# A change to a kernel

A Trainium2 kernel in raw Bass. Each change is traced through the code before it is run; then its result is given, and at the end why.

## The inputs

From the reference program:

~~~python
kernel_name = 'mk_xattn_ffn_d4_seqx_r8_530e8c'
~~~

The reference program's inputs, by name, type and shape:

~~~text
x: float32 [4, 256, 256]
itok_BxS_13_99985: int32 [4, 256]
ctx_2048: float32 [4, 256, 256]
L0_ffn_w1: float32 [682, 256]
L0_ffn_w3: float32 [682, 256]
L0_ffn_w2: float32 [256, 682]
L1_xattn_w: float32 [256]
L1_xattn_u: float32 [256]
L1_ffn_gate_weight: float32 [64, 256]
L1_ffn_inv_mapping: int32 [8, 8]
L1_ffn_mask_up_W: float32 [8, 256, 8]
L1_ffn_gate_W: float32 [8, 176, 256]
L1_ffn_gate_qa: float32 [8, 8, 8, 256]
L1_ffn_gate_qb: float32 [8, 8, 176, 8]
L1_ffn_gate_scale: float32 [8, 176]
L1_ffn_up_W: float32 [8, 176, 256]
L1_ffn_up_qa: float32 [8, 8, 8, 256]
L1_ffn_up_qb: float32 [8, 8, 176, 8]
L1_ffn_up_scale: float32 [8, 176]
L1_ffn_down_W: float32 [8, 256, 176]
L1_ffn_down_qa: float32 [8, 8, 8, 176]
L1_ffn_down_qb: float32 [8, 8, 256, 8]
L1_ffn_down_scale: float32 [8, 256]
L1_ffn_sh_gate_W: float32 [352, 256]
L1_ffn_sh_up_W: float32 [352, 256]
L1_ffn_sh_down_W: float32 [256, 352]
L2_xattn_Wq: float32 [256, 256]
L2_xattn_bq: float32 [256]
L2_xattn_Wkv: float32 [256, 512]
L2_xattn_bkv: float32 [512]
L2_xattn_Wp: float32 [256, 256]
L2_xattn_bp: float32 [256]
L2_ffn_w1: float32 [704, 256]
L2_ffn_w2: float32 [704, 256]
L2_ffn_w3: float32 [256, 704]
L3_xattn_Wq: float32 [256, 256]
L3_xattn_Wg: float32 [256, 256]
L3_xattn_bg: float32 [256]
L3_xattn_Wkv: float32 [512, 256]
L3_xattn_Wo: float32 [256, 256]
L3_ffn_gate_w: float32 [1024, 256]
L3_ffn_up_w: float32 [1024, 256]
L3_ffn_down_w: float32 [256, 1024]
~~~

## The kernel

This version passes the check below. Parts that the changes do not touch are left out, as marked.

~~~python
from contextlib import ExitStack
import math
import concourse.bass as bass
from concourse import mybir
ALU = mybir.AluOpType
ACT = mybir.ActivationFunctionType
AX = mybir.AxisListType
F32 = mybir.dt.float32
BF16 = mybir.dt.bfloat16
I32 = mybir.dt.int32
I16 = mybir.dt.int16
F16 = mybir.dt.float16
F32R = mybir.dt.float32r
P = 128
D = 256
KC = D // P
# ... lines 17 to 37 left out
MX_MAX = 448.0
LN_EPS = 1e-5
ARENA = 158
# ... lines 41 to 46 stand in the diff
    H0 = a["L0_ffn_w1"].shape[0]
    H1 = a["L1_ffn_sh_gate_W"].shape[0]
    H2 = a["L2_ffn_w1"].shape[0]
    H3 = a["L3_ffn_gate_w"].shape[0]
    with ExitStack() as ctx:
# ... lines 52 to 79 left out
        def over_arena(words, at):
            name = f"arena_split{len(split_names)}"
            split_names.append(name)
# ... lines 83 to 86 left out
        class Cut:
            def __init__(self, kb):
                self.at = int(kb * 256)
            def __call__(self, shape, dt=F32, parts=P):
                n = 1
                for s in shape:
                    n *= s
                words = n if dt in (F32, I32, F32R) else (n + 1) // 2
                if dt == F32R:
                    self.at = -(-self.at // 8) * 8
                    words = -(-words // 8) * 8
                    v = over_arena(words, self.at)[0:parts, 0:n]
                else:
                    v = arena[0:parts, self.at:self.at + words]
                self.at += words
                assert self.at <= ARENA * 256, self.at / 256
                if dt not in (F32, F32R):
                    v = v.bitcast(dt)
                if len(shape) > 1:
                    names = "abcdef"[:len(shape)]
                    v = v.rearrange(f"p ({' '.join(names)}) -> p {' '.join(names)}",
                                    **{c: s for c, s in zip(names[1:], shape[1:])})
                return v
        c = Cut(0)
# ... lines 111 to 115 left out
        c = Cut(c.at / 256)
        w_l0 = [c([6, D]), c([6, D]), c([KC, H0])]
        wt_l0 = [c([KC, H0], F32R), c([KC, H0], F32R), c([6, D], F32R)]
# ... lines 119 to 124 stand in the diff
        assert c.at / 256 <= 34
        c = Cut(ARENA - 24 - 18)
        late_at = c.at / 256
        w_l2 = [c([6, D]), c([6, D]), c([KC, H2])]
# ... lines 129 to 131 left out
        c = Cut(75.5)
# ... lines 133 to 143 left out
        lx_kv_nat = Cut(-(-c.at // 8) / 32)([4, D])
# ... lines 145 to 150 left out
        tern_s.append(c([32]))
        assert c.at / 256 <= late_at
        lx_kv_t = Cut(75.5)([KC, 2 * D])
        lx_masked = Cut(14)([BATCH, KC, P])
        kv = Cut(79.5)([2, TT, KC, P + 1])
        lx_min = Cut(14)([TT // 2 * KC, P])
        c = Cut(45.0625)
        slots = []
        for _ in range(2):
            slots.append(dict(
                main=c([2, D]), rest=c([D]), qa=c([D]),
# ... lines 162 to 168 left out
        assert c.at / 256 <= 75.5
        tern_tmp2 = Cut(8)([6 * D])
        c = Cut(0)
        wk = dict(w=wku[:, 0, :], u=wku[:, 1, :], **{n: c([KC, 2, SEQ + 1]) for n in ("o", "p", "q")},
                  **{n: c([TH, KC, 2, SEQ]) for n in ("e1", "e2", "e3", "e4")})
        assert c.at / 256 <= 45.0625
        c = Cut(0)
        gate_rows = Cut(0)([2, TOK], F32R)
# ... lines 177 to 181 left out
        c.at = -(-c.at // 8) * 8
# ... lines 183 to 185 left out
        assert c.at / 256 <= 45.25
        c = Cut(0)
# ... lines 188 to 191 left out
        q_s = [c([HEADS, HALF], BF16) for _ in range(TH)]
        assert c.at / 256 <= 75.5
        q3 = [Cut(at)([4, HEADS, 8, HD], BF16) for at in (c.at / 256 - 16, 75.5)]
        c = Cut(92)
# ... lines 196 to 202 left out
        c2 = Cut(75.5)
# ... lines 204 to 206 left out
        assert c2.at / 256 <= 84.25
# ... lines 208 to 211 left out
        assert c2.at / 256 <= 92
        w16 = Cut(88)([6, D], BF16)
        wp2 = hid_buf[:, 1, :].rearrange("p (k n) -> p k n", k=KC)
        assert c.at / 256 <= late_at
        c2 = Cut(0)
        att_y = xc[:, :, :, :].rearrange("p h k t -> p (h k t)").bitcast(I16).rearrange("p (s t) -> p s t", t=TOK)
        att_yt = c2([8, TT, P], I16)
        assert c2.at / 256 <= k_end
        o_tok, o_t = q_tok, k_tok.rearrange("p a h b d -> p (a h b d)").rearrange("p (k t) -> p k t", k=KC)
        c = Cut(0)
        wt_l2 = [c([KC, H2], F32R), c([KC, H2], F32R), c([6, D], F32R)]
        lx_nat = [c([KC, D]), c([KC, D]), c([KC, D])]
        lx_t = [c([KC, D]), c([KC, D]), c([KC, D])]
        c3 = Cut(c.at / 256)
# ... lines 226 to 236 left out
        c = Cut(c3.at / 256)
        wt_l3 = [c([KC, H3]), c([KC, H3]), c([8, D])]
        assert c.at / 256 <= late_at
        c = Cut(0)
# ... lines 241 to 251 left out
        load = {n: sem("load_" + n) for n in ("ctx", "x", "tid", "l0", "l1", "mu", "moe0", "moe1",
                                               "l2w", "l2x", "l2", "l3x", "l3", "rows", "gate0", "gate1")}
        turned, evac_act, evac_dve = sem("turned"), sem("evac_act"), sem("evac_dve")
        weights_fixed = sem("weights_fixed")
# ... lines 256 to 276 left out
        pj_ready, pj_used, bias_split = (sem(n) for n in ("pj_ready", "pj_used", "bias_split"))
# ... lines 278 to 280 left out
        q_turned = [sem(f"q_turned_{t}") for t in ("first", "half", "rest")]
# ... lines 282 to 300 left out
        def down_bank(t):
            return {TT - 2: 7, TT - 1: 0}.get(t, 6)
        def turn_in(rows, nat, dst, wait, fixed):
            full = rows // P
            todo = [(r, 2) for r in range(0, full - 1, 2)]
            if full % 2:
                todo.append((full - 1, 1))
            todo = [(r * P, [P] * n) for r, n in todo]
            if rows % P:
                todo.append((full * P, [rows % P]))
            for r0, ws in todo:
                turns = [(P, w, k * 256 + j * P, nat[0:w, r0 // P + j, k * P:(k + 1) * P])
                         for k in range(KC) for j, w in enumerate(ws)]
                n = sum(ws)
                groups.append((turns, [(dst[:, :, r0:r0 + n], P, 0, 256, n)], wait, fixed))
        def turn_out(cols, nat, dst, wait, fixed):
            full = cols // P
            for c0 in range(0, full, 2):
                n = min(2, full - c0)
                turns = [(P, P, j * 256 + r * P, nat[:, r, (c0 + j) * P:(c0 + j + 1) * P])
                         for j in range(n) for r in range(KC)]
                groups.append((turns, [(dst[:, c0:c0 + n, :], P, 0, 256, 256)], wait, fixed))
            if cols % P:
                w = cols % P
                turns = [(w, P, r * P, nat[:, r, full * P:cols]) for r in range(KC)]
                groups.append((turns, [(dst[0:w, full:full + 1, :], w, 0, 256, 256)], wait, fixed))
        marks = {}
        def mark(name, f):
            first = len(groups)
            f()
            marks[name] = (first, len(groups))
        def halves(w):
            flat = w.rearrange("p a b -> p (a b)").bitcast(BF16)
            return flat[:, 0:6 * D], flat[:, 6 * D:12 * D]
# ... lines 335 to 342 stand in the diff
                    turns = [(P, P, j * P, nat[:, 4 * h + j, k * P:(k + 1) * P]) for j in range(4)]
                    groups.append((turns, [(dst[:, k, h * HALF:(h + 1) * HALF].unsqueeze(1), P, 0, 512, 512)],
                                   wait, 0))
        mark("x", lambda: tokens_turned(x_nat, x_t, (load["x"], 16)))
        mark("ctx", lambda: tokens_turned(ctx_nat, ctx_t, (load["ctx"], 16)))
        def three(ws, wts, h, wait, fixed):
# ... lines 349 to 355 stand in the diff
            turns = [(P, NE, k * NE, gw_nat[0:NE, k * P:(k + 1) * P]) for k in range(KC)]
            groups.append((turns, [(gw_t[:, :, :], P, 0, NE, NE)], (load["mu"], 16 * 6), 0))
            turns = [(NE, P, k * P, mu_nat[:, k, :, :].rearrange("p f k -> p (f k)")) for k in range(KC)]
            groups.append((turns, [(mu_t[0:NE, :].unsqueeze(1), NE, 0, 256, 256)], (load["mu"], 16 * 6), 0))
        mark("small", small)
# ... lines 361 to 364 left out
        mark("lx", lx)
        mark("l3", lambda: three(w_l3, wt_l3, H3, (mx_fixed, 12), 0))
        by_dve = [g % 2 == 1 and not marks["l1"][0] <= g < marks["small"][1] and g < marks["l3"][0] for g in range(len(groups))]
# ... lines 368 to 370 left out
        def evacuated(eng, upto):
            for g in (upto - 2, upto - 1):
                eng.wait_ge(*copied(g))
        def part_of(name, part):
            g0, g1 = marks[name]
            if part is None:
                return range(g0, g1)
            i, n = part
            return range(g0 + (g1 - g0) * i // n, g0 + (g1 - g0) * (i + 1) // n)
        def pe_turn(pe, name, part=None):
            for g in part_of(name, part):
                turns, _, wait, fixed = groups[g]
                if g >= 2:
                    pe.wait_ge(*copied(g - 2))
                if wait:
                    pe.wait_ge(*wait)
                if fixed:
                    pe.wait_ge(weights_fixed, fixed)
                for m, w, col, src in turns:
                    last = pe.transpose(ps[0:m, 6 + g % 2, col:col + w], src, ident[0:src.shape[0], 0:src.shape[0]])
                last.then_inc(turned, 1)
        def copy_out(eng, name, dve, part=None):
            for g in part_of(name, part):
                if by_dve[g] != dve:
                    continue
                eng.wait_ge(turned, g + 1)
                for dst, m, col, step, n in groups[g][1]:
                    k = dst.shape[1]
                    src = ps[0:m, 6 + g % 2, col:col + k * step].rearrange("p (k n) -> p k n", k=k)[:, :, 0:n]
                    if dve:
                        last = eng.tensor_copy(dst, src)
                    else:
                        last = eng.activation(dst, src, ACT.Copy)
                last.then_inc(evac_dve if dve else evac_act, 1)
        def std_ffn(name, wts, h):
            ch = chunks(h)
            return dict(name=name, n=len(ch), rows=[w for _, w in ch],
                        w1=lambda k, i: wts[0][:, k, ch[i][0]:ch[i][0] + ch[i][1]],
                        w3=lambda k, i: wts[1][:, k, ch[i][0]:ch[i][0] + ch[i][1]],
                        w2=lambda i, o: wts[2][0:ch[i][1], i, o * P:(o + 1) * P])
        def ffn_lag(s):
            return 2 if s["split"] else 1
        l0x = dict(name="l0x", n=4 * KC, rows=[P] * 4 * KC,
                   w1=lambda k, i: ctx_t[:, k, i * P:(i + 1) * P], w3=None,
                   w2=lambda i, o: ctx_t[:, i % KC, (i // KC) * SEQ + o * P:(i // KC) * SEQ + (o + 1) * P])
        l0 = std_ffn("l0", wt_l0, H0)
        l1 = std_ffn("l1", wt_l1, H1)
        l2 = std_ffn("l2", wt_l2, H2)
        unit = split_unit = 0
        for s in (l0x, l0, l1, l2):
# ... lines 421 to 425 left out
        LN = dict(l0x=0, l0=1, wkv=2, l1=3, l2x=4, l2=5, l3x=6, l3=7)
        def ln_bank(name, h):
# ... lines 428 to 431 left out
            return 4 if (name, h) in (("l0x", 0), ("l1", 0), ("l2", 0)) else 6
        def ln_row_bank(name, h):
            return 5 if (name, h) == ("l3", 0) else ln_bank(name, h) + 1
        INSIDE = dict(l0x=(("l0x", 1), ("l0", 0)), l0=(("l0", 1), ("wkv", 0)), l1=(None, None),
                      l2=(("l2", 1), ("l3x", 0)))
# ... lines 437 to 446 left out
        def wkv_part(h, k):
            kk = xn_t[:, k, tok(h)].rearrange("p (b s) -> p b s", b=2)
            W = {a: wk[a][:, h, k] for a in ("e1", "e2", "e3", "e4")}
# ... lines 450 to 452 left out
        def wkv_half(h):
            W = {a: wk[a][:, h].rearrange("p k b s -> p k (b s)") for a in ("e1", "e2", "e3", "e4")}
# ... lines 455 to 465 left out
        def row_copy(eng, tile, r, src, s):
            eng.dma_start(tile[r:r + src.shape[0]].bitcast(F32), src.bitcast(F32)).then_inc(s, 16)
        def load_gates(eng, f, part):
            done, tile = load[f"gate{f % 2}"], gate_rows[:, f % 2, :]
            for r in ((0, 2 * NK, 32, 32 + 2 * NK, 64), (NK, 32 + NK, 64 + NK))[part]:
                row_copy(eng, tile, r, gate_parts[f * NK:(f + 1) * NK, part, :], done)
            row_copy(eng, tile, 96 + part, gate_parts[NE + f:NE + f + 1, part, :], done)
# ... lines 473 to 501 left out
        def _(sp):
# ... lines 503 to 506 left out
            def rows_in(dst, src, s):
                full = src.shape[0] // P
                sp.dma_start(dst[:, 0:full, :], src[0:full * P, :].rearrange("(c p) d -> p c d", p=P)).then_inc(s, 16)
                if src.shape[0] % P:
                    sp.dma_start(dst[0:src.shape[0] % P, full, :], src[full * P:, :]).then_inc(s, 16)
            for w, n in zip(w_l0, ("L0_ffn_w1", "L0_ffn_w3", "L0_ffn_w2")):
                rows_in(w, a[n], load["l0"])
            for w, n in zip(w_l1, ("L1_ffn_sh_gate_W", "L1_ffn_sh_up_W", "L1_ffn_sh_down_W")):
# ... lines 515 to 525 left out
            for w, n in zip(w_l2, ("L2_ffn_w1", "L2_ffn_w2", "L2_ffn_w3")):
                rows_in(w, a[n], load["l2"])
            for w, n in zip(w_l3, ("L3_ffn_gate_w", "L3_ffn_up_w", "L3_ffn_down_w")):
                rows_in(w, a[n], load["l3"])
            def load_slot(f, s):
# ... lines 531 to 533 left out
                def go(dst, src, columns=False):
                    sp.dma_start(dst, src, allow_slow_non_contiguous=columns).then_inc(done, 16)
                for j, (w, qb, qa, sc) in enumerate((
# ... lines 537 to 540 left out
                    go(b["rest"][r0:r0 + REST], a[w][f1, P:INNER].rearrange("f p d -> p (f d)"))
# ... lines 542 to 552 left out
                go(b["dqa"][0:64, PACK:], dqa[:, 0:P])
                go(b["dqa"][0:64, 64:PACK], dqa[:, P:INNER])
                for i in range(KC):
# ... lines 556 to 561 stand in the diff
            def rows(tile, r, src, s):
                row_copy(sp, tile, r, src, s)
            sp.wait_ge(mu_split, 1)
            for f in range(NF):
                for o in range(KC):
                    for c_, part in enumerate((0, 0, 1)):
                        rows(mu_rows[:, f, :], 32 * o + NK * c_,
                             mu_parts[f * NK:(f + 1) * NK, part, o * P:(o + 1) * P], load["rows"])
# ... lines 570 to 572 left out
            for part in range(2):
                load_gates(sp, 1, part)
            for f in range(2, NF):
# ... lines 576 to 579 left out
                for part in range(2):
                    load_gates(sp, f, part)
                if f == 5:
# ... lines 583 to 585 left out
                        sp.dma_start(d, w.rearrange("(k p) n -> p k n", p=P)).then_inc(load["l2w"], 16)
                    sp.dma_start(bias_row[:, 0, :], bkv[0:D].unsqueeze(0)).then_inc(load["l2w"], 16)
                    sp.dma_start(bias_row[:, 1, :], a["L2_xattn_bq"].unsqueeze(0)).then_inc(load["l2w"], 16)
# ... lines 589 to 598 stand in the diff
                    sp.wait_ge(ln_var, 2 * LN["l2x"] + 1)
                for i in range(2 * h, 2 * h + 2):
                    sp.dma_start_transpose(k_s[:, :, i * P:(i + 1) * P], k3[:, i].rearrange("p h j c d -> p (h j c d)")
# ... lines 602 to 628 left out
            sp.wait_ge(x_ready, 2 * LN["l2"] + 2)
            for w, n in zip(lx_nat, ("L3_xattn_Wq", "L3_xattn_Wg", "L3_xattn_Wo")):
# ... lines 631 to 640 left out
        def _(pool):
            made = 0
            def step(ins):
                nonlocal made
                made += 1
                ins.then_inc(pool_step, 1)
                pool.wait_ge(pool_step, made)
# ... lines 648 to 653 left out
            pool.sem_inc(const_ready, 1)
# ... lines 655 to 668 left out
            pool.sem_inc(const_ready, 1)
            pool.wait_ge(x_ready, 2 * LN["wkv"] + 2)
            for b in slots:
                step(pool.memset(b["rest"], 0.0))
# ... lines 673 to 675 left out
            pool.sem_inc(slots_clear, 1)
            for i in range(12):
# ... lines 678 to 683 left out
                step(pool.tensor_tensor(v, v, qf, ALU.subtract))
# ... lines 685 to 690 left out
            step(pool.tensor_copy(bias_parts[0:1], bias_row))
            step(pool.tensor_tensor(bias_rest, bias_row, bias_parts[0:1], ALU.subtract))
            step(pool.tensor_copy(bias_mid, bias_rest))
# ... lines 694 to 710 stand in the diff
            pool.sem_inc(bias_split, 1)
            A = att_small
            for u in range(UNITS):
                t, i = divmod(u, HEADS)
# ... lines 715 to 718 left out
            pool.wait_ge(x_ready, 2 * LN["l2"] + 2)
# ... lines 720 to 730 left out
            def rounded_by(v, power):
                qf = power.rearrange("p (a b) -> p a b", b=MX_BLOCK)
                step(pool.tensor_tensor(v, v, qf, ALU.add))
                step(pool.tensor_tensor(v, v, qf, ALU.subtract))
# ... lines 735 to 748 left out
        def _(pe):
# ... lines 750 to 777 left out
            def ffn(s, between=None):
# ... lines 779 to 781 left out
                def down(h, i):
# ... lines 783 to 793 left out
                    for o in range(KC):
                        for part in hid:
                            last = mm(ps[:, 4 + o, :], s["w2"](i, o), part[0:r], i == 0 and part is hid[0],
                                      i == s["n"] - 1 and part is hid[-1])
                    last.then_inc(hid_used, 1)
                for h in range(TH):
# ... lines 800 to 807 left out
                    for i in range(s["n"]):
# ... lines 809 to 827 left out
                        if between:
                            between(h * s["n"] + i)
                for i in range(s["n"] - lag, s["n"]):
                    down(TH - 1, i)
            def ternary(n):
                pe.wait_ge(tern_part, n)
                if n == 1:
                    pe.wait_ge(xn_ready, 2)
                mm(ps[:, 7, 0:6], ones[:, :], tern_s[n - 1][:, 0:6], True, True).then_inc(tern_sum, 1)
            def sums(n, at):
                def go(i):
                    if i == at:
                        ternary(n)
                return go
            pe.wait_ge(const_ready, 1)
            pe_turn(pe, "x")
            ln_mean_of("l0x", 0)
            pe_turn(pe, "ctx")
            ln_var_of("l0x", 0)
# ... lines 847 to 854 stand in the diff
            ln_rows_of("wkv", 1)
            pe.wait_ge(xn_ready, 2 * LN["wkv"] + 2)
            pe_turn(pe, "l1", (0, 2))
            def turned(m, bank, col, src):
                n = src.shape[0]
                return pe.transpose(ps[0:m, bank, col:col + n], src, ident[0:n, 0:n])
            def turn_codes(f, s, second):
# ... lines 862 to 867 left out
                else:
                    for k in range(KC):
                        turned(P, 1, k * PACK, b["rest"][0:PACK, k * P:(k + 1) * P])
# ... lines 871 to 889 left out
            pe_turn(pe, "l1", (1, 2))
            pe_turn(pe, "small")
            evacuated(pe, marks["small"][1])
# ... lines 893 to 936 left out
            ffn(l1, norm_and_router)
# ... lines 938 to 1067 left out
            def keys(g):
                if g == 0:
                    pe.wait_ge(load["l2w"], 16 * 6)
                    pe.wait_ge(bias_split, 1)
# ... lines 1072 to 1095 left out
            for part in VALUE_PARTS[0:2]:
                value_part(*part)
            pe.wait_ge(pj_used, 4)
            ln_var_of("l2x", 1)
            for part in VALUE_PARTS[2:4]:
                value_part(*part)
# ... lines 1102 to 1166 left out
            ln_mean_of("l2", 0)
            pe.wait_ge(att_o_used, TT)
            pe.wait_ge(att_exp, UNITS)
            out_turned(1, (2, 3))
            ln_var_of("l2", 0)
            pe.wait_ge(ot_copied, 4)
# ... lines 1173 to 1179 stand in the diff
            ln_mean_of("l3x", 1)
            def batch(b):
                return slice(b * SEQ, (b + 1) * SEQ)
# ... lines 1183 to 1195 left out
            for b in range(BATCH):
# ... lines 1197 to 1209 left out
                if b:
                    pe_turn(pe, "l3", (b - 1, BATCH - 1))
# ... lines 1212 to 1223 left out
            evacuated(pe, marks["l3"][1])
            def tokens_turned_back(src, h, banks):
                for k in range(KC):
                    for j in range(4):
                        t = 4 * h + j
                        last = pe.transpose(ps[:, banks[k], j * P:(j + 1) * P], src[:, k, t * P:(t + 1) * P],
# ... lines 1230 to 1324 left out
        def _(act):
# ... lines 1326 to 1336 left out
            def ln_high(name, h):
                if name in SPLIT:
                    act.wait_ge(xn_ready, 2 * LN[name] + h + 1)
                    act.activation(xn_parts[name][0][:, :, tok(h)], xn_t[:, :, tok(h)], ACT.Copy).then_inc(xn_high, 1)
            def hidden_high(s, h, i):
# ... lines 1342 to 1345 left out
                act.activation(hid_parts[s["name"]][0:r, v % 3, 0, :], hid_buf[0:r, u % 2, :], ACT.Copy
                               ).then_inc(hid_high, 1)
            def ffn(s, func, scale=None, between=None):
                for h in range(TH):
                    at = ln_steps(s["n"], h)
                    norm = INSIDE[s["name"]][h]
                    for i in range(s["n"]):
                        u = s["u0"] + h * s["n"] + i
                        r = s["rows"][i]
                        act.wait_ge(hid_ready, u + 1)
                        if u >= 2:
                            act.wait_ge(gated, u - 1)
                        act.activation(act_buf[0:r, u % 2, :], ps[0:r, 2 * (u % 2), :], func,
                                       scale=1.0 if scale is None else scale[0:r, :]).then_inc(act_ready, 1)
                        if s["split"] and h * s["n"] + i:
                            hidden_high(s, *divmod(h * s["n"] + i - 1, s["n"]))
                        if between:
                            between(h * s["n"] + i)
                        if norm and i == at["sq"]:
                            ln_sq_of(*norm)
                        if norm and i == at["sd"]:
                            ln_sd_of(*norm)
                        if norm and i == at["parts"]:
                            ln_high(*norm)
                if s["split"]:
                    hidden_high(s, TH - 1, s["n"] - 1)
            act.wait_ge(const_ready, 1)
            copy_out(act, "x", False)
# ... lines 1374 to 1381 stand in the diff
                nonlocal passed
                passed += 1
                ins.then_inc(act_step, 1)
# ... lines 1385 to 1392 left out
            def weights(h):
                W, _, _ = wkv_half(h)
# ... lines 1395 to 1399 left out
            def inverse(h):
                W, _, _ = wkv_half(h)
# ... lines 1402 to 1410 left out
            copy_out(act, "l1", False, (0, 2))
# ... lines 1412 to 1417 left out
            copy_out(act, "l1", False, (1, 2))
            copy_out(act, "small", False)
            ln_sq_of("l1", 1)
            def norm_and_router(i):
# ... lines 1422 to 1426 left out
                if i == 4:
                    act.wait_ge(rt_wdt, 1)
                    act.activation(rt["wdT"][0:NE, :].rearrange("p (a b) -> p a b", a=2), ps[0:NE, 6:8, :], ACT.Copy
                                   ).then_inc(rt_wdt_sb, 1)
            ffn(l1, ACT.Silu, None, norm_and_router)
            def copy_first(f, s):
                b = slots[s]
                act.wait_ge(moe_turn_a, f * 2 + 1)
                act.activation(b["qaT"][:, 0, :], ps[:, 1, 0:256], ACT.Copy)
                act.activation(b["dqa_restT"][0:PACK], ps[0:PACK, 1, 320:384], ACT.Copy)
                act.activation(b["dqaT"], ps[:, 1, 256:320], ACT.Copy).then_inc(moe_ev_act, 1)
            def copy_second(f, s):
                b = slots[s]
                act.wait_ge(moe_turn_a, f * 2 + 2)
                act.activation(b["restT"][:, 0, :], ps[:, 1, 0:KC * PACK], ACT.Copy)
                act.activation(b["qbT"], ps[:, 1, 256:384], ACT.Copy)
                act.activation(b["qb_restT"], ps[:, 1, 384:384 + PACK], ACT.Copy).then_inc(moe_ev_act, 1)
            def key_values(t):
                act.wait_ge(lx_made, t + 1)
                act.activation(kv[:, :, t, :, 0:P],
                               ps[:, lx_bank(t), :].rearrange("p (j m n) -> p j m n", j=2, n=P), ACT.Copy).then_inc(lx_copied, 1)
# ... lines 1448 to 1456 left out
            act.activation(gate_parts[0:GATES, 0, :].rearrange("p (a b) -> p a b", a=2), ps[0:GATES, 6:8, :],
                           ACT.Copy).then_inc(rt_gates_sb, 1)
# ... lines 1459 to 1463 left out
            def weight_rows(n):
                act.wait_ge(moe_wrm, n + 1)
                act.activation(moe["wr"][:, n % 2, :], ps[:, 7, :], ACT.Copy).then_inc(moe_wr, 1)
            def scalar_rows(n):
                act.wait_ge(moe_srm, n + 1)
                act.activation(moe["sr"][:, n % 2, :], ps[:, 7, :], ACT.Copy).then_inc(moe_sr, 1)
            def x_high(n):
                act.wait_ge(moe_xe, n + 1)
                act.activation(moe["xe_parts"][:, n % 2, 0], moe["xe"], ACT.Copy).then_inc(moe_xh, 1)
            def unit(f, s, h, final):
                n = f * 2 + h
                act.wait_ge(moe_h, n * 3 + 1)
                act.activation(moe["s"][:, 0, :], ps[:, 2, :], ACT.Silu).then_inc(moe_s, 1)
                act.wait_ge(moe_h, n * 3 + 3)
                act.activation(moe["s"][64:PACK, 1, :], ps[0:REST, 4, :], ACT.Silu).then_inc(moe_s, 1)
# ... lines 1479 to 1497 left out
            def keys(g):
                act.wait_ge(pj_ready, g + 1)
                act.activation(k_tok[:, g, :, :, :].rearrange("p h j d -> p j h d"), ps[:, 7, :].rearrange(
                    "p (j h d) -> p j h d", j=2, d=HD), ACT.Copy).then_inc(pj_used, 1)
            def queries(g):
                act.wait_ge(pj_ready, 4 + g + 1)
                act.activation(q_tok[:, 2 * g:2 * g + 2, :].rearrange("p t c -> p (t c)"),
                               ps[:, (6 if g >= 2 else 0) + g % 2, :], ACT.Copy,
                               scale=1.0 / math.sqrt(HD)).then_inc(pj_used, 1)
            def key_copied(h, c_, ready, done):
                act.wait_ge(ready, h + 1)
                act.activation(key_part(h, c_), key_rows(h), ACT.Copy).then_inc(done, 1)
# ... lines 1510 to 1536 left out
            for o in range(KC):
                act.wait_ge(v_round, o + 1)
                act.activation(vn_t[:, o, :], v_t[:, o, :], ACT.Copy, bias=-ROUND).then_inc(vn_ready, 1)
# ... lines 1540 to 1549 left out
            def probs_copy(u):
# ... lines 1551 to 1553 left out
                act.activation(att_yt[:, u % 8].rearrange("p a b -> p (a b)"), ps[:, 7, :].bitcast(I16), ACT.Copy
                               ).then_inc(att_copied_act, 1)
            for u in range(UNITS + 4):
                if u < UNITS:
# ... lines 1558 to 1573 stand in the diff
            copy_out(act, "lx", False)
            ln_sq_of("l3x", 1)
            act.wait_ge(load["l3x"], 16 * 5)
            for b in range(BATCH):
# ... lines 1578 to 1590 left out
                if b:
                    copy_out(act, "l3", False, (b - 1, BATCH - 1))
                if b == 2:
                    ln_sq_of("l3", 0)
            def tokens_copied(n, dst, bank, done):
                h, k = n // 4, n % 2
                act.wait_ge(xt_turned, n + 1)
                act.activation(dst[:, 4 * h:4 * h + 4, k * P:(k + 1) * P],
                               ps[:, bank, :].rearrange("p (t d) -> p t d", t=4), ACT.Copy).then_inc(done, 1)
            def quantised_copied(n, bank):
                h, k = divmod(n, 2)
                act.wait_ge(xq_turned, n + 1)
                act.activation(xq_t[:, k, tok(h)], ps[:, bank, :], ACT.Copy).then_inc(xq_copied, 1)
# ... lines 1604 to 1611 left out
            def gate_act(t):
# ... lines 1613 to 1615 left out
                act.activation(h_act.rearrange("p (a b) -> p a b", a=2), ps[:, 0:2, :], ACT.Silu).then_inc(m_act, 1)
            def hidden_copied(t):
# ... lines 1618 to 1620 left out
                act.activation(hq_t[:, t % 2].rearrange("p a b -> p (a b)").rearrange("p (a b) -> p a b", a=2), ps[:, 4:6, :],
                               ACT.Copy).then_inc(m_htc, 1)
            def last_gate(c_):
                act.wait_ge(m_gu, 2 * TT - 1 + 2 * c_)
                act.wait_ge(m_mul, TT - 1)
                act.activation(h_act[:, 512 * c_:512 * c_ + 512], ps[:, c_, :], ACT.Silu).then_inc(m_act, 1)
            def last_copied(c_):
# ... lines 1628 to 1630 left out
                act.activation(hq_t[:, t % 2, 4 * c_:4 * c_ + 4, :].rearrange("p a b -> p (a b)"), ps[:, 4 + c_, :],
                               ACT.Copy).then_inc(m_htc, 1)
# ... lines 1633 to 1651 left out
        def _(dve):
            made = 0
            def step(ins):
                nonlocal made
                made += 1
                ins.then_inc(dve_step, 1)
                dve.wait_ge(dve_step, made)
            TS, TTN, STT = dve.tensor_scalar, dve.tensor_tensor, dve.scalar_tensor_tensor
            def b3(v, n):
                return v.unsqueeze(2).to_broadcast([P, v.shape[1], n])
            def ln_xc_of(name, h):
                dve.wait_ge(ln_mean, 2 * LN[name] + h + 1)
                b = ln_bank(name, h)
                TTN(xc[:, h], x_t[:, :, tok(h)], ps[:, b:b + 1, :].to_broadcast([P, KC, HALF]), ALU.subtract
# ... lines 1666 to 1679 left out
            def add_y(h, scalar=None):
# ... lines 1681 to 1683 left out
                return STT(x_t[:, :, tok(h)], y, scalar, x_t[:, :, tok(h)], ALU.mult, ALU.add)
            def ln_low(name, h):
                if name in SPLIT:
                    dve.wait_ge(xn_high, 2 * SPLIT[name] + h + 1)
                    high, low = xn_parts[name]
                    TTN(low[:, :, tok(h)], xn_t[:, :, tok(h)], high[:, :, tok(h)], ALU.subtract).then_inc(xn_low, 1)
            def hidden_low(s, h, i):
# ... lines 1691 to 1693 left out
                TTN(parts[0:r, v % 3, 1, :], hid_buf[0:r, u % 2, :], parts[0:r, v % 3, 0, :], ALU.subtract
                    ).then_inc(hid_low, 1)
            def ffn(s, gate, y_scale=None, between=None, lead=None):
                def summed(h):
                    dve.wait_ge(hid_used, s["u0"] + (h + 1) * s["n"])
                    add_y(h, y_scale).then_inc(x_ready, 1)
                for h in range(TH):
                    at = ln_steps(s["n"], h)
                    norm = INSIDE[s["name"]][h]
                    if lead:
                        lead(h)
                    for i in range(s["n"]):
                        u = s["u0"] + h * s["n"] + i
                        r = s["rows"][i]
                        dve.wait_ge(act_ready, u + 1)
                        if s["split"] and (h or i >= 2):
                            dve.wait_ge(hid_low, s["v0"] + h * s["n"] + i - 1)
                        elif u >= 2:
                            dve.wait_ge(hid_used, u - 1)
                        gate(h, i, r, act_buf[0:r, u % 2, :], ps[0:r, 2 * (u % 2), :], ps[0:r, 2 * (u % 2) + 1, :],
                             hid_buf[0:r, u % 2, :]).then_inc(gated, 1)
                        if s["split"] and h * s["n"] + i:
                            hidden_low(s, *divmod(h * s["n"] + i - 1, s["n"]))
                        if h and i == ffn_lag(s) - 1:
                            summed(h - 1)
                        if between:
                            between(h * s["n"] + i)
                        if norm and i == at["xc"]:
                            ln_xc_of(*norm)
                        if norm and i == at["diag"]:
                            ln_diag_of(*norm)
                        if norm and i == at["xn"]:
                            ln_xn_of(*norm)
                        if norm and i == at["parts"]:
                            ln_low(*norm)
# ... lines 1729 to 1736 stand in the diff
                def piece(i):
                    if i == 0:
                        dve.wait_ge(*wait)
                        step(dve.memset(st, 0.0))
                    if i < len(parts):
                        w, r, col = parts[i]
                        ins = dve.tensor_reduce(st[0:r, col:col + 1], w, AX.XY if len(w.shape) == 3 else AX.X,
                                                ALU.add, apply_absolute_value=True)
                        if i == len(parts) - 1:
                            ins.then_inc(tern_part, 1)
                        else:
                            step(ins)
                    if i == TERN_SUM + 1:
                        dve.wait_ge(tern_sum, n)
                        step(dve.tensor_reduce(st[:, 8:11], ps[:, 7, 0:6].rearrange("p (a b) -> p a b", b=2), AX.X,
                                               ALU.add))
                        if n == 2:
                            dve.sem_inc(tern_part, 1)
                        step(TS(st[:, 8:11], st[:, 8:11], 1.0 / (h * D), None, ALU.mult))
                        if n == 2:
                            step(TS(st[:, 8:11], st[:, 8:11], 1e-8, None, ALU.add))
# ... lines 1758 to 1763 stand in the diff
                        i_ = col // 2
                        t = tmp[0:r, 0:w.free_size() if callable(w.free_size) else w.free_size]
# ... lines 1766 to 1773 stand in the diff
                qf = power.rearrange("p (a b) -> p a b", b=MX_BLOCK)
                flat = v.rearrange("p a b -> p (a b)")
                step(dve.tensor_reduce(scale, v, AX.X, ALU.max, apply_absolute_value=True))
                step(TS(scale, scale, 1.0 / MX_MAX, 1e-30, ALU.mult, ALU.max))
                step(dve.reciprocal(back, scale))
                if between:
                    between()
# ... lines 1781 to 1787 left out
                last = TTN(v, v, qf, ALU.subtract)
# ... lines 1789 to 1792 left out
            copy_out(dve, "x", True)
            dve.wait_ge(evac_act, 2)
            dve.wait_ge(evac_dve, 2)
            dve.sem_inc(x_ready, 2)
            ln_xc_of("l0x", 0)
            copy_out(dve, "ctx", True)
            ln_diag_of("l0x", 0)
            ln_xn_of("l0x", 0)
# ... lines 1801 to 1804 left out
            step(TTN(tok_mask[:, 1, :], ge_mask[:, 0, :], ge_mask[:, 1, :], ALU.subtract))
            step(TTN(tok_mask[:, 2, :], ge_mask[:, 1, :], ge_mask[:, 2, :], ALU.subtract))
            step(dve.tensor_copy(tok_mask[:, 3, :], ge_mask[:, 2, :]))
# ... lines 1808 to 1815 stand in the diff
            def mx_scales(i):
                v = w_l3_all[:, 2 * i:2 * i + 2, :].rearrange("p a b -> p (a b)").rearrange("p (a b) -> p a b", b=MX_BLOCK)
                step(dve.tensor_reduce(mx_sc[:, 0, 16 * i:16 * i + 16], v, AX.X, ALU.max, apply_absolute_value=True))
# ... lines 1819 to 1821 left out
            ffn(l0, gate_l0, between=mx_scales)
            def maxima(n):
# ... lines 1824 to 1830 left out
                STT(W["e1"], o0, w, kk, ALU.add, ALU.subtract).then_inc(wk_d, 1)
                STT(W["e3"], kk, u, o0, ALU.add, ALU.subtract).then_inc(wk_g, 1)
# ... lines 1833 to 1852 left out
            def quotient(h):
# ... lines 1854 to 1857 left out
                step(STT(W["e3"], W["e4"], 2.0, W["e3"], ALU.subtract, ALU.mult))
                TTN(x_t[:, :, tok(h)], x_t[:, :, tok(h)], W["e3"], ALU.subtract).then_inc(x_ready, 1)
# ... lines 1860 to 1894 left out
            def copy_first_main(f, s):
# ... lines 1896 to 1899 left out
                TTN(b["mainT"][:, 1, :], ps[:, 3, :], b["mainT"][:, 0, :], ALU.subtract)
            def copy_first_codes(f, s):
                b = slots[s]
                dve.wait_ge(moe_ev_act, f * 2 + 1)
                TTN(b["qaT"][:, 1, :], ps[:, 1, 0:256], b["qaT"][:, 0, :], ALU.subtract).then_inc(moe_ev_dve, 1)
# ... lines 1905 to 1909 left out
            def copy_second_codes(f, s):
                b = slots[s]
                dve.wait_ge(moe_ev_act, f * 2 + 2)
                TTN(b["restT"][:, 1, :], ps[:, 1, 0:KC * PACK], b["restT"][:, 0, :], ALU.subtract
# ... lines 1914 to 1916 left out
            dve.wait_ge(*copied(marks["small"][1] - 1))
# ... lines 1918 to 1922 left out
            TTN(mu_parts[g, 1], mu_t[g], mu_parts[g, 0], ALU.subtract).then_inc(mu_split, 1)
# ... lines 1924 to 1934 left out
            def norm_and_router(i):
# ... lines 1936 to 1939 left out
                if i == 2:
# ... lines 1941 to 1944 left out
                    dve.sem_inc(exp_in, 1)
# ... lines 1946 to 1955 left out
            def chosen():
# ... lines 1957 to 1961 left out
                STT(R["wd"], R["mr"][:, :, 0:NE], -2.0, R["sc"][:, :, 0:NE], ALU.is_equal, ALU.mult).then_inc(rt_wd, 1)
# ... lines 1963 to 1971 left out
            dve.sem_inc(exp_in, 1)
# ... lines 1973 to 1983 left out
            TTN(gate_parts[0:GATES, 1, :].rearrange("p (a b) -> p a b", a=2), ps[0:GATES, 6:8, :],
                gate_parts[0:GATES, 0, :].rearrange("p (a b) -> p a b", a=2), ALU.subtract).then_inc(gate_split, 1)
# ... lines 1986 to 1990 left out
            def x_low(n):
                dve.wait_ge(moe_xh, n + 1)
                parts = moe["xe_parts"]
                TTN(parts[:, n % 2, 1], moe["xe"], parts[:, n % 2, 0], ALU.subtract).then_inc(moe_xl, 1)
# ... lines 1995 to 2019 left out
            def key_rounded(h):
                v = key_rows(h)
                step(TS(v, v, ROUND, ROUND, ALU.add, ALU.subtract))
                TTN(v, v, b3(A["sk"][:, 4 * HEADS * h:4 * HEADS * (h + 1)], HD), ALU.mult).then_inc(k_round, 1)
            def key_rest(h, c_, ready, done):
                v = key_rows(h)
                dve.wait_ge(ready, h + 1)
                TTN(key_part(h, 2) if c_ else v, v, key_part(h, c_), ALU.subtract).then_inc(done, 1)
            def query_piece(h, i):
                if h == 1 and i == 2:
                    dve.wait_ge(load["l2"], 16 * 8)
# ... lines 2031 to 2035 left out
                if i == 2:
                    o = q3[h].rearrange("p t h c d -> p (t h) c d")
                    step(TS(o[:, :, 0, :], v, ROUND, ROUND, ALU.add, ALU.subtract))
# ... lines 2039 to 2045 left out
            def key_features(h):
                dve.wait_ge(lx_exp_r, h + 1)
                v = lx_keys_of(h)
                STT(v, v, 0.0, lx_min, ALU.max, ALU.add).then_inc(lx_keys, 1)
# ... lines 2050 to 2058 left out
            def unit(f, s, h, final):
# ... lines 2060 to 2113 left out
                for i in TERN2.get(n, ()):
                    tern2(i)
# ... lines 2116 to 2119 left out
                    fold_scales(f + 2, s)
            dve.wait_ge(x_ready, 2 * LN["l1"] + 4)
            dve.sem_inc(moe_x, 1)
# ... lines 2123 to 2129 stand in the diff
            x_low(0)
            weighted_codes(0)
            corrected(1)
# ... lines 2133 to 2172 left out
            def out_added(h, banks):
                for o in range(KC):
                    dve.wait_ge(att_done, 2 * h + o + 1)
                    last = STT(x_t[:, o, tok(h)], ps[:, banks[o], :], A["bpp"][:, o:o + 1], x_t[:, o, tok(h)],
# ... lines 2177 to 2180 left out
            def tile_out(t):
# ... lines 2182 to 2184 left out
                STT(o_tok[:, t, :].rearrange("p (h d) -> p h d", d=HD),
# ... lines 2186 to 2198 left out
            ln_xc_of("l2", 0)
            out_copied(1, (2, 3))
            ln_diag_of("l2", 0)
            ln_xn_of("l2", 0)
            ln_low("l2", 0)
            out_added(1, (6, 7))
            ffn(l2, gate_std)
            copy_out(dve, "lx", True)
# ... lines 2207 to 2213 left out
            def query_features(b):
# ... lines 2215 to 2217 left out
                STT(lx_q[:, b % 2], ps[:, 0, :].rearrange("p (k t) -> p k t", k=KC), 0.0, lx_qmin[:, b % 2], ALU.max,
# ... lines 2219 to 2222 left out
            for b in range(BATCH):
# ... lines 2224 to 2246 left out
                if b % 2:
                    dve.wait_ge(lx_x, b + 1)
                    dve.sem_inc(x_ready, 1)
# ... lines 2250 to 2254 left out
            tokens_quantised(0, between=lambda: ln_xc_of("l3", 1)).then_inc(xq_ready, 1)
# ... lines 2256 to 2322 left out
~~~

## The check

Each version is built for the chip and then run in the instruction-level simulator with its race detector on. The run must end, and the outputs must be finite and agree with the reference within bounds. A version can fail by a data race, a semaphore race, a deadlock, NaN or inf, wrong values, a read of memory that it has not written, or a refusal by the build. The simulator fills memory that was never written with NaN and refuses most reads of bytes that still belong to an earlier tile.

## Change 1, to the kernel above

~~~diff
--- before.py
+++ after.py
@@ -41,6 +41,7 @@
 SPLIT = dict(l0=0, l2=1)
 TERN_SUM = 6
 TERN_UNIT = 9
+TERN_COPIED = 12
 def chunks(n):
     return [(a, min(P, n - a)) for a in range(0, n, P)]
 def build(nc, a, out, stop=None):
@@ -119,6 +120,10 @@
         tern_tmp = c([6 * D])
         tern_s = [c([32])]
         assert c.at / 256 <= 75
+        c = Cut(0)
+        ternary_16 = {"l0": [c([6 * D], BF16) for _ in range(3)]}
+        ternary_back = {"l0": [c([6 * D], BF16) for _ in range(3)]}
+        assert c.at / 256 <= 20
         c = Cut(0)
         xn_parts = {"l0": [c([KC, TOK], F32R) for _ in range(2)]}
         hid_parts = {"l0": c([3, 2, HALF], F32R)}
@@ -335,8 +340,8 @@
         w2_16, w3_16 = halves(w_l2[0])
         w1_back, w2_back = halves(w_l2[1])
         w3_back = w_l2[2].rearrange("p a b -> p (a b)").bitcast(BF16)[:, 0:6 * D]
-        ternary_16 = [w16.rearrange("p a b -> p (a b)"), w2_16, w3_16]
-        ternary_back = [w1_back, w2_back, w3_back]
+        ternary_16["l2"] = [w16.rearrange("p a b -> p (a b)"), w2_16, w3_16]
+        ternary_back["l2"] = [w1_back, w2_back, w3_back]
         def tokens_turned(nat, dst, wait):
             for h in range(TH):
                 for k in range(KC):
@@ -349,7 +354,6 @@
             turn_in(h, ws[0], wts[0], wait, fixed)
             turn_in(h, ws[1], wts[1], wait, fixed)
             turn_out(h, ws[2], wts[2], wait, fixed)
-        mark("l0", lambda: three(w_l0, wt_l0, H0, None, 1))
         mark("l1", lambda: three(w_l1, wt_l1, H1, (load["l1"], 16 * 5), 0))
         def small():
             turn_in(2 * D, lx_kv_nat, lx_kv_t, (load["l3x"], 16), 0)
@@ -556,6 +560,11 @@
                     go(b["d"][:, i, 0:64].rearrange("p (k r) -> p k r", k=NK),
                        a["L1_ffn_down_qb"][f1, :, i * P:(i + 1) * P, :].rearrange("f k p r -> p (f k) r"))
                 go(b["s_down"], a["L1_ffn_down_scale"][f1].rearrange("f (c p) -> p (f c)", p=P), True)
+            def ternary_turned(name, first):
+                for src, dst, at in zip(ternary_16[name], ternary_back[name], (first, first, first + 1)):
+                    sp.wait_ge(weights_fixed, at)
+                    sp.dma_start_transpose(dst.rearrange("p (a b) -> p a b", b=P), src).then_inc(load[name], 16)
+            ternary_turned("l0", 1)
             sp.wait_ge(slots_clear, 1)
             load_slot(0, 0)
             load_slot(1, 1)
@@ -589,10 +598,8 @@
                     for j, b in enumerate((bkv[D:2 * D], a["L2_xattn_bp"])):
                         sp.dma_start(out_bias[:, j, :], b.rearrange("(k p) -> p k", p=P),
                                      allow_slow_non_contiguous=True).then_inc(load["l2w"], 16)
+            ternary_turned("l2", 4)
             sp.wait_ge(bias_split, 2)
-            for src, dst in zip(ternary_16, ternary_back):
-                sp.dma_start_transpose(dst.rearrange("p (a b) -> p a b", b=P), src).then_inc(load["l2"], 16)
-            sp.wait_ge(bias_split, 3)
             for h in range(TH):
                 sp.wait_ge(k_split, h + 1)
                 if h == 0:
@@ -694,17 +701,6 @@
             step(pool.tensor_copy(bias_parts[32:33], bias_rest))
             step(pool.tensor_tensor(bias_rest, bias_rest, bias_mid, ALU.subtract))
             step(pool.tensor_copy(bias_parts[64:65], bias_rest))
-            pool.sem_inc(bias_split, 1)
-            pool.wait_ge(weights_fixed, 2)
-            full = H2 // P
-            for w, o in zip(w_l2[0:2], ternary_16[0:2]):
-                o = o.rearrange("p (a b) -> p a b", b=D)
-                step(pool.tensor_copy(o[:, 0:full], w[:, 0:full]))
-                step(pool.tensor_copy(o[0:H2 % P, full], w[0:H2 % P, full]))
-                step(pool.memset(o[H2 % P:P, full], 0.0))
-            o = ternary_16[2].rearrange("p (k n) -> p k n", k=KC)
-            step(pool.memset(o[:, :, H2:], 0.0))
-            step(pool.tensor_copy(o[:, :, 0:H2], w_l2[2]))
             pool.sem_inc(bias_split, 1)
             pool.wait_ge(moe_srm, 2 * NF)
             step(pool.memset(k3[:, :, :, :, 3, :].rearrange("p i h j d -> p (i h j) d"), 0.0))
@@ -847,8 +843,7 @@
             ln_rows_of("l0x", 0)
             evacuated(pe, marks["ctx"][1])
             ffn(l0x, sums(1, TERN_SUM))
-            pe_turn(pe, "l0")
-            evacuated(pe, marks["l0"][1])
+            pe.wait_ge(weights_fixed, 3)
             ffn(l0)
             ln_mean_of("wkv", 1)
             ln_var_of("wkv", 1)
@@ -1173,7 +1168,7 @@
             out_projected(1, 0, 6)
             ln_rows_of("l2", 0)
             out_projected(1, 1, 7)
-            pe.wait_ge(weights_fixed, 3)
+            pe.wait_ge(weights_fixed, 6)
             ffn(l2)
             pe_turn(pe, "lx")
             evacuated(pe, marks["lx"][1])
@@ -1374,8 +1369,20 @@
             ln_sq_of("l0x", 0)
             copy_out(act, "ctx", False)
             ln_sd_of("l0x", 0)
-            ffn(l0x, ACT.Silu)
-            copy_out(act, "l0", False)
+            def ternary_copied(name, wts, h, i):
+                full, src, dst = h // P, ternary_back[name][i], wts[i]
+                act.wait_ge(load[name], 16 * (8 if i == 2 else 7))
+                if i == 2:
+                    act.activation(dst.rearrange("p c (k j) -> p c k j", j=P),
+                                   src.rearrange("p (k c j) -> p c k j", k=KC, j=P), ACT.Copy).then_inc(weights_fixed, 1)
+                else:
+                    v = src.rearrange("p (r k j) -> p k r j", k=KC, j=P)
+                    act.activation(dst[:, :, 0:full * P].rearrange("p k (r j) -> p k r j", j=P), v[:, :, 0:full], ACT.Copy)
+                    act.activation(dst[:, :, full * P:], v[:, :, full, 0:h % P], ACT.Copy)
+            def first_ternary(i):
+                if TERN_COPIED <= i < TERN_COPIED + 3:
+                    ternary_copied("l0", wt_l0, H0, i - TERN_COPIED)
+            ffn(l0x, ACT.Silu, between=first_ternary)
             ffn(l0, ACT.Silu, tern_s[0][:, 8:9])
             passed = 0
             def then(ins):
@@ -1558,16 +1565,11 @@
                     exponentials(u)
                 if u >= 4 and copied_by_act(u - 4):
                     probs_copy(u - 4)
-            act.wait_ge(load["l2"], 16 * 8)
             act.wait_ge(att_v, UNITS)
-            full = H2 // P
-            for dst, src in zip(wt_l2[0:2], ternary_back[0:2]):
-                v = src.rearrange("p (r k j) -> p k r j", k=KC, j=P)
-                act.activation(dst[:, :, 0:full * P].rearrange("p k (r j) -> p k r j", j=P), v[:, :, 0:full], ACT.Copy)
-                act.activation(dst[:, :, full * P:], v[:, :, full, 0:H2 % P], ACT.Copy)
+            for i in range(2):
+                ternary_copied("l2", wt_l2, H2, i)
             ln_sq_of("l2", 0)
-            act.activation(wt_l2[2].rearrange("p c (k j) -> p c k j", j=P),
-                           ternary_back[2].rearrange("p (k c j) -> p c k j", k=KC, j=P), ACT.Copy).then_inc(weights_fixed, 1)
+            ternary_copied("l2", wt_l2, H2, 2)
             ln_sd_of("l2", 0)
             ln_high("l2", 0)
             ffn(l2, ACT.Sigmoid)
@@ -1729,8 +1731,12 @@
                 if s["split"]:
                     hidden_low(s, TH - 1, s["n"] - 1)
                 summed(TH - 1)
-            def ternary(ws, h, st, tmp, wait, n):
+            def ternary(ws, outs, h, st, tmp, wait, n):
                 full = h // P
+                o = [v.rearrange("p (a b) -> p a b", b=D) for v in outs[0:2]]
+                o.append(outs[2].rearrange("p (k n) -> p k n", k=KC))
+                into = [o[i][:, 0:full, :] for i in range(2)] + [o[i][0:h % P, full, :] for i in range(2)] + [o[2][:, :, 0:h]]
+                rest = {TERN_SUM + 1: o[0][:, full, :], TERN_SUM + 2: o[1][:, full, :], TERN_SUM + 4: o[2][:, :, h:]}
                 parts = [(ws[i][:, 0:full, :], P, 2 * i) for i in range(2)]
                 parts += [(ws[i][0:h % P, full, :], h % P, 2 * i + 1) for i in range(2)]
                 parts += [(ws[2], P, 4)]
@@ -1758,6 +1764,8 @@
                         step(TS(st[:, 12:15], st[:, 8:11], 0.5, None, ALU.mult))
                         step(TS(st[:, 16:19], st[:, 8:11], -0.5, None, ALU.mult))
                         step(TTN(st[:, 20:21], st[:, 9:10], st[:, 10:11], ALU.mult))
+                    if i in rest:
+                        step(dve.memset(rest[i], 0.0))
                     at = {TERN_SUM + 1: [0], TERN_SUM + 2: [1], TERN_SUM + 3: [2, 3], TERN_SUM + 4: [4]}
                     for j in at.get(i, []):
                         w, r, col = parts[j]
@@ -1766,8 +1774,8 @@
                         if len(w.shape) == 3:
                             t = t.rearrange("p (a b) -> p a b", a=w.shape[1])
                         step(TS(t, w, st[0:r, 16 + i_:17 + i_], None, ALU.is_lt))
-                        step(STT(w, w, st[0:r, 12 + i_:13 + i_], t, ALU.is_gt, ALU.subtract))
-                    if i == TERN_SUM + 4:
+                        step(STT(into[j], w, st[0:r, 12 + i_:13 + i_], t, ALU.is_gt, ALU.subtract))
+                    if i in (TERN_SUM + 3, TERN_SUM + 4):
                         dve.sem_inc(weights_fixed, 1)
                 return piece
             def mx_quant(v, power, scale, back, n, step, scaled=True, rounded=True, between=None):
@@ -1808,8 +1816,7 @@
             def gate_l0x(h, i, r, s, ga, up, hid):
                 step(TTN(hid, ga, s, ALU.mult))
                 return TTN(hid, hid, tok_mask[:, i // KC, tok(h)], ALU.mult)
-            ffn(l0x, gate_l0x, between=ternary(w_l0, H0, tern_s[0], tern_tmp, (load["l0"], 16 * 5), 1))
-            copy_out(dve, "l0", True)
+            ffn(l0x, gate_l0x, between=ternary(w_l0, ternary_16["l0"], H0, tern_s[0], tern_tmp, (load["l0"], 16 * 5), 1))
             def gate_l0(h, i, r, s, ga, up, hid):
                 return STT(hid, up, tern_s[0][0:r, 20:21], s, ALU.mult, ALU.mult)
             dve.wait_ge(load["l3"], 16 * 3)
@@ -2123,7 +2130,7 @@
             copy_second_main(0, 0)
             copy_second_codes(0, 0)
             fold_scales(1, 1)
-            tern2 = ternary(w_l2, H2, tern_s[1], tern_tmp2, (load["l2"], 16 * 5), 2)
+            tern2 = ternary(w_l2, ternary_16["l2"], H2, tern_s[1], tern_tmp2, (load["l2"], 16 * 5), 2)
             TERN2 = {4: (0,), 5: (1,), 6: (2, 3), 7: (4,), TERN_UNIT: (TERN_SUM + 1,), 11: (TERN_SUM + 2,),
                      12: (TERN_SUM + 3,), 13: (TERN_SUM + 4,)}
             corrected(0)
~~~

### Trace

1. The hunks in order.
 - `TERN_COPIED = 12`.
 - `ternary_16["l0"]` and `ternary_back["l0"]` at Cut(0), six bf16 tiles of 6*D.
 - The l2 entries become dictionary items.
 - `mark("l0")` is removed, so group numbers change (banks 6 and 7, `turned`, `evac_*`).
 - SP gets `ternary_turned("l0", 1)` and `ternary_turned("l2", 4)`, on `weights_fixed` and `load[name]`. The old three transposes and one `bias_split` wait go.
 - Pool loses its copies, one `bias_split` increment and the wait on `weights_fixed` 2.
 - PE waits `weights_fixed` 3 before l0 and 6 before l2.
 - ACT gets `ternary_copied`, inside l0x at indices 12 to 14 and around the l2 norm.
 - DVE's `ternary` takes `outs`, writes bf16 there, clears the padding and increments `weights_fixed` twice.
 - The l0 `copy_out` on DVE goes, and the two calls of `ternary` pass `outs`.

2. Space at Cut(0). Each tile is 1536 * 2 = 3072 bytes, so six are 18 KiB, under the assert of 20. `ternary_16["l0"]` is 0 to 9 KiB and `ternary_back["l0"]` is 9 to 18 KiB. `w_l0` starts after lines 111-115, which are left out. The x and ctx turns that use the first buffers are evacuated before PE starts `ffn(l0x)`. DVE reaches piece 7 only after `act_ready` for unit 7, so the turned inputs are dead by then. What else stands at 16 to 18 KiB is not printed.

3. Do the l0 writes overtake the next users? `xn_parts["l0"]` covers 0 to 16 KiB. ACT writes its high part in `ln_high("l0", 0)` in l0x's second half. The copies run at h=1, i=4, 5, 6 and come before the norm steps of the same i. `at["parts"]` is in left-out code. If it is 6 or later, ACT's strict FIFO puts the reads first, and `ln_low` waits `xn_high`. `hid_parts` from 16 KiB is written only in l0.

4. DVE pieces. Piece 7 clears `o[0][:, full]` and writes part 0. Piece 8 clears `o[1][:, full]` and writes part 1. Piece 9 writes the remainders 2 and 3 over the cleared rows, then increments. Piece 10 clears `o[2][:, :, h:]`, writes part 4 and increments. `into[j]` has the shape of `parts[j]` in all five cases. The values are -1, 0 and 1, exact in bf16. Each operation is in `step`, which waits for its completion before `dve.sem_inc`.

5. The l2 alias: `w2_16` and `w3_16` are halves of `w_l2[0]`. Does writing `w2_16` at piece 8 destroy source still needed? It is the first 3072 bytes of `w_l2[0]`. With full = 5 those are words 0 to 767, chunks 0 to 2, consumed at piece 7. The remainder is chunk 5, words 1280 to 1535, inside `w3_16`. It is read at piece 9, before piece 10 writes `w3_16`. The transposes into `w_l2[1]` wait 4, after piece 9. The one into `w_l2[2]` waits 5, after piece 10. This closes.

6. `weights_fixed`. l0: DVE makes 1 and 2, and ACT's third copy makes 3. ACT's increment follows `load["l0"]` at 128, hence the third transpose, hence value 2. l2: 4, 5, 6 by the same chain. PE's waits for 3 and 6 match. No other increment of it is printed.

7. `bias_split`. Pool's first increment now follows `bias_parts`, meeting PE's wait for 1. The next follows the `k3` memset, meeting SP's wait for 2. The counts agree.

8. The Pool wait that was removed. `tern_tmp2` is at 8 to 14 KiB. `att_yt` occupies 16 KiB from Cut(0) below `k_end`, which suggests that `k3` lies there. The memset now waits only `moe_srm` at 2*NF, where before `weights_fixed` 2 also covered DVE's last use of the temporary. Does `moe_srm` follow the last tern piece, in unit 13? That depends on NF, the place of `k3` and PE's unit code, all left out. It stays open.

9. Losing `evacuated(l0)` on PE: can l0's down write banks 4 and 5 before l0x's last `add_y` has read them? `down(0, 0)` needs l0's hidden parts. DVE makes the low ones after `summed(TH - 1)` in its own queue, so the hidden chain orders it. The l1 groups use `copied(g - 2)`, derived from the new list, and bank parity follows g in both writer and reader.

10. The load semaphore on l0. Five loads bring it to 80, and DVE waits for 80 before piece 0, so these are done before any transpose. SP then runs:
 - transpose A after `weights_fixed` 1, `.then_inc(load[name], 16)`;
 - transpose B after the same 1;
 - transpose C after 2.
 A and B read `ternary_16[0]` and `[1]`; C reads `[2]`. All three add 16 to the same semaphore.
 ACT runs `act.wait_ge(load[name], 16 * (8 if i == 2 else 7))`. For i = 0 and 1 the value is 112 = 80 + 32, meant as A and B landed.

11. Is C kept from issuing until ACT has passed 112? SP's only wait before C is `weights_fixed` 2, which DVE gives at piece 10. ACT waits at index 12. Nothing from ACT feeds SP there. C can be issued while A or B is in flight. Then A and C, or B and C, or partial increments of all three, can reach 112.

12. Does one queue order them? The Trainium skill's page "DMA: Bandwidth & Descriptors" says that completion is not FIFO per issuing engine. It warns that with two DMAs in flight on one semaphore, a wait for the earlier one's count can be filled by the later one's engines. So ACT at i = 0 may read `ternary_back["l0"][0]` before A has landed, and at i = 1 `[1]` before B. The wait for 128 at i = 2 needs all three, but comes after both copies.

13. Older uses differ. `load["l2"]` at 80 is waited before any transpose is issued, and the old ACT code waited 128, the full sum, before the first copy. `load["l3x"]` at 16 has its later four loads behind `x_ready`. In the printed code the wait at 7 is new in kind.

14. The l2 call has the same waits: A and B after 4, C after 5, and ACT's at 112. For l2 ACT first waits `att_v` at UNITS, which is late in time but is not shown to follow the transposes.

15. Weighing. The arithmetic, aliases and phase counts hold. The fault met first is the wait for `16 * 7` on `load["l0"]`, which the increment of the third transpose can help meet. The missing order exists on every schedule, though stale data would appear only on some. The detector should name it as a semaphore race before any wrong value. The open `k3` and `tern_tmp2` question ranks second, as a data race. A pass remains possible if the simulator treats transposes of one SP queue as completing in order.

Verdict before the run: it fails with a semaphore race (chance of passing: 30 in 100).

### Result

The version failed with a semaphore race.

~~~text
SemaphoreRace: Activation (I-5662) waits for semaphore $107 load_l0 >= 112, which can be met by SP (I-81) (incremented it to 96), SP (I-83) (incremented it to 112) and also by SP (I-83) (incremented it to 112), SP (I-85) (incremented it to 128): on hardware the wait may pass after either.
~~~

## Trying a fix

Steps 10 to 14 found this: Activation's wait for `load_l0` >= 112 can count SP (I-85), the third transpose, in place of earlier increments. `ternary_copied` must wait for the complete 128. That one line mends l0 and keeps the three transposes unblocked by ACT.

~~~diff
--- before.py
+++ after.py
@@ -1372,5 +1372,5 @@
             def ternary_copied(name, wts, h, i):
                 full, src, dst = h // P, ternary_back[name][i], wts[i]
-                act.wait_ge(load[name], 16 * (8 if i == 2 else 7))
+                act.wait_ge(load[name], 16 * 8)
                 if i == 2:
                     act.activation(dst.rearrange("p c (k j) -> p c k j", j=P),
~~~

Five loads and three transposes add exactly 128, so no increment is left over to stand in for another. The l0 wait at index 12 needs DVE piece 10, which needs only earlier ACT units, so no cycle arises; l2 regains its old count. The remaining risk is a hidden data race: the `k3` memset against `tern_tmp2`, or the earlier DVE writes to `w16`. Both rest on left-out lines, and a pass is more likely than not. Chance of passing: 72 in 100.

The patched version failed with a data race.

~~~text
RaceCondition: Single-core race (core 0)
WRITE(arena) without proper synchronization with prior op READ(arena) which is DVE instruction #537, but this WRITE is only synchronized with DVE instructions through #533.
Prior Instruction I-7995 : DVE TensorScalarPtr wait:S[dve_step]>=178 out=[dt.bfloat16@arena_set+60928:[[80896, 128], [768, 2], [1, 704]]] in=[dt.float32@arena_set+32768:[[40448, 128], [1, 1408]], dt.float32@arena_set+29590:[[40448, 128], [1, 1]], dt.float32@arena_set+2048:[[40448, 128], [1, 1408]]] op0=AluOpType.is_gt reverse0=False op1=AluOpType.subtract reverse1=False apply_transpose=False is_tensor_scalar_addr=False is_scalar_tensor_tensor=True is_tensor_tensor_scan=False negate_second_output=False  update:S[dve_step]++1
[cut]
~~~

### A second try, on top of the first

The semaphore race is gone; a data race it hid now shows. The message is cut before naming the writer. Its prior read is DVE #537, the last STT of the l2 ternary: out at 119 KiB is `w3_16`, and an input at word 2048, 8 KiB, is `tern_tmp2`. The writer is synchronized only through #533. It is likely Pool's `k3` memset, the question left open in step 8. The change removed `pool.wait_ge(weights_fixed, 2)`, which had ordered that memset after the temporary's last use; `moe_srm` at `2 * NF` alone likely precedes piece 10's end. A repair must restore that order. DVE's second l2 increment, value 5, follows the completed STT. Pool is the place because the work gated by its later `bias_split` increment inherits the order.

~~~diff
--- before.py
+++ after.py
@@ -703,4 +703,5 @@
             step(pool.tensor_copy(bias_parts[64:65], bias_rest))
             pool.sem_inc(bias_split, 1)
+            pool.wait_ge(weights_fixed, 5)
             pool.wait_ge(moe_srm, 2 * NF)
             step(pool.memset(k3[:, :, :, :, 3, :].rearrange("p i h j d -> p (i h j) d"), 0.0))
~~~

Value 5 comes only after DVE #537 has completed, so the memset can no longer overtake its read of `tern_tmp2`. ACT's increment to 6 follows the third transpose and so value 5, and cannot stand in for it. The old Pool wait stood at the same place for the same DVE work, so a deadlock is unlikely. The risk is that the cut line names another writer, or that a further overlap in left-out lines shows. Chance of passing: 80 in 100.

The patched version passed the check.

The patched version passed, simulator only and not run on a chip, and it cures both faults. That the racing writer was the `k3` memset was a guess at left-out lines and a cut message; the pass shows only that it was the memset or work ordered behind it. The full count gives up the overlap of ACT's first two copies with the third transpose. The l2 call was never reported alone.

## Why change 1 failed

The deciding rule, in the message and on the Trainium skill's DMA page: completion is not FIFO per issuing engine, and DMAs in flight on one semaphore can fill each other's count. Before the change, l0 was turned by PE without these DMAs, and ACT's l2 copies waited for the full sum.

The second fault has its own rule: a write that reuses memory must be ordered after the last read of it. `moe_srm` at `2 * NF` does not cover the last l2 piece. Pool's wait on `weights_fixed` 2, needed for its copies, also gave that order and left with them. Value 5 restores it, since `step` completes the piece's last operation before the increment.

By the skill page a chip is exposed to the first fault too: ACT could copy stale bytes as weights. No chip run shows it.

The trace in hindsight. The forecast was right. Step 11 decided it, and step 12 supplied the completion rule.

Steps 2, 3 and 13 rest partly on left-out lines. Step 8's placing of `k3` is a guess.

The result settles the doubt about the wait at 112 for l0. Step 14's l2 case was not reported separately. With the 128 wait alone the check found a data race against DVE's last l2 piece, as steps 8 and 15 had feared. The pass with `pool.wait_ge(weights_fixed, 5)` bears out that the removed Pool wait mattered, though no printed message names the writer or the bytes shared.

To carry over. When a change lets a consumer wait for part of the DMAs on one semaphore, check whether the increments of a later DMA on it are ordered after that wait, or after the increments that the wait counts. If they are ordered after neither, the wait does not show that the earlier ones landed. Waiting for the full sum, using a separate semaphore, or issuing the later DMA only after the earlier ones have landed closes the gap. When a change removes a wait along with the work it served, check which later writes in that queue also relied on it.
